# Merging the residual row's layernorm statistics into the per-batch variance and power operations on the Pool engine, moving the x_dev product to the Scalar engine, and reordering the Vector step

A Trainium2 kernel in raw Bass, reviewed for correctness before it was run.

## The reference

~~~python
import numpy as np
import jax
import jax.numpy as jnp
def _softmax(x, axis=-1):
    return jax.nn.softmax(x, axis=axis)
def _gelu(x):
    return jax.nn.gelu(x, approximate=True)
def _silu(x):
    return jax.nn.silu(x)
def _sigmoid(x):
    return jax.nn.sigmoid(x)
def _layernorm(x, axis=-1, eps=1e-05):
    m = jnp.mean(x, axis=axis, keepdims=True)
    v = jnp.var(x, axis=axis, keepdims=True)
    return (x - m) / jnp.sqrt(v + eps)
def _scatter_add(tgt, idx, src, axis=0):
    return tgt.at[idx].add(src)
def _segment_sum(src, seg, n):
    return jax.ops.segment_sum(src, seg, n)
kernel_name = 'mk_xattn_ffn_d1_seqx_r4_4ace4d'
def setup_inputs(seed: int=0):
    np.random.seed(seed)
    _w = jnp.asarray
    def _rec_inputs():
        import jax
        import jax.numpy as jnp
        _rk = jax.random.key(seed)
        x = -0.0003929 + 0.9999 * jax.random.normal(jax.random.fold_in(_rk, 1), (32, 100, 256), jnp.float32)
        _lenS = 100 - jax.random.randint(jax.random.fold_in(_rk, 7), (32,), 0, max(1, 100 // 4) + 1, jnp.int32)
        _lenS2 = 361 - jax.random.randint(jax.random.fold_in(_rk, 8), (32,), 0, max(1, 361 // 4) + 1, jnp.int32)
        _ctx_768P = jax.random.normal(jax.random.fold_in(_rk, 11), (32, 16, 192), jnp.float32)
        _ctx_768c = jax.random.dirichlet(jax.random.fold_in(_rk, 511), 0.3 * jnp.ones((16,), jnp.float32), (32, 361))
        _ctx_768t = jnp.einsum('bsk,bkd->bsd', _ctx_768c, _ctx_768P)
        _ctx_768t = _ctx_768t * jax.lax.rsqrt(jnp.mean(jnp.square(_ctx_768t)) + 1e-12) * 0.953939
        ctx_768 = -7.36909e-05 + 0.999899 * (_ctx_768t + 0.3 * jax.random.normal(jax.random.fold_in(_rk, 611), (32, 361, 192), jnp.float32))
        return (x, ctx_768)
    x, ctx_768 = _rec_inputs()
    def _L0_xattn_setup():
        import jax, jax.numpy as jnp
        import numpy as np
        EPS = 1e-05
        def layernorm(x, g, b):
            mu = jnp.mean(x, axis=-1, keepdims=True)
            var = jnp.mean(jnp.square(x - mu), axis=-1, keepdims=True)
            return (x - mu) * jax.lax.rsqrt(var + EPS) * g + b
        key = jax.random.key(seed)
        ks = jax.random.split(key, 12)
        B, L1, L2 = (8, 512, 512)
        D1, D2, E = (256, 192, 256)
        s1, s2, se = (D1 ** (-0.5), D2 ** (-0.5), E ** (-0.5))
        return {'modality1': jax.random.normal(ks[0], (B, L1, D1), jnp.float32), 'modality2': jax.random.normal(ks[1], (B, L2, D2), jnp.float32), 'ln1_g': jnp.ones((D1,), jnp.float32), 'ln1_b': jnp.zeros((D1,), jnp.float32), 'ln2_g': jnp.ones((D2,), jnp.float32), 'ln2_b': jnp.zeros((D2,), jnp.float32), 'Wq': jax.random.normal(ks[2], (D1, E), jnp.float32) * s1, 'bq': jax.random.normal(ks[3], (E,), jnp.float32) * 0.01, 'Wk': jax.random.normal(ks[4], (D2, E), jnp.float32) * s2, 'bk': jax.random.normal(ks[5], (E,), jnp.float32) * 0.01, 'Wv': jax.random.normal(ks[6], (D2, E), jnp.float32) * s2, 'bv': jax.random.normal(ks[7], (E,), jnp.float32) * 0.01, 'Wo': jax.random.normal(ks[8], (E, D1), jnp.float32) * se, 'bo': jax.random.normal(ks[9], (D1,), jnp.float32) * 0.01}
    _L0_xattn_all = _L0_xattn_setup()
    _L0_xattn_in = {k: v for k, v in _L0_xattn_all.items() if k in ('ln1_g', 'ln1_b', 'ln2_g', 'ln2_b', 'Wq', 'bq', 'Wk', 'bk', 'Wv', 'bv', 'Wo', 'bo')}
    del _L0_xattn_all
    def _L0_ffn_setup():
        import jax, jax.numpy as jnp
        import numpy as np
        B, S, DIM = (4, 512, 256)
        INTER = int(int(DIM * 4) * 0.25)
        E = 32 - 1
        K = 4 - 1
        def _gelu(t):
            return jax.nn.gelu(t, approximate=False)
        key = jax.random.key(seed)
        ks = jax.random.split(key, 12)
        s = 0.02
        return {'x': jax.random.normal(ks[0], (B, S, DIM), jnp.float32), 'ws1': jax.random.normal(ks[1], (DIM, INTER), jnp.float32) * s, 'bs1': jnp.zeros((INTER,), jnp.float32), 'ws2': jax.random.normal(ks[2], (INTER, DIM), jnp.float32) * s, 'bs2': jnp.zeros((DIM,), jnp.float32), 'We1': jax.random.normal(ks[3], (E, DIM, INTER), jnp.float32) * s, 'Be1': jnp.zeros((E, INTER), jnp.float32), 'We2': jax.random.normal(ks[4], (E, INTER, DIM), jnp.float32) * s, 'Be2': jnp.zeros((E, DIM), jnp.float32), 'Wr': jax.random.normal(ks[5], (DIM, E), jnp.float32) * s, 'br': jnp.zeros((E,), jnp.float32)}
    _L0_ffn_all = _L0_ffn_setup()
    _L0_ffn_in = {k: v for k, v in _L0_ffn_all.items() if k in ('ws1', 'bs1', 'ws2', 'bs2', 'We1', 'Be1', 'We2', 'Be2', 'Wr', 'br')}
    del _L0_ffn_all
    return {'x': x, 'ctx_768': ctx_768, 'L0_xattn_ln1_g': _L0_xattn_in['ln1_g'], 'L0_xattn_ln1_b': _L0_xattn_in['ln1_b'], 'L0_xattn_ln2_g': _L0_xattn_in['ln2_g'], 'L0_xattn_ln2_b': _L0_xattn_in['ln2_b'], 'L0_xattn_Wq': _L0_xattn_in['Wq'], 'L0_xattn_bq': _L0_xattn_in['bq'], 'L0_xattn_Wk': _L0_xattn_in['Wk'], 'L0_xattn_bk': _L0_xattn_in['bk'], 'L0_xattn_Wv': _L0_xattn_in['Wv'], 'L0_xattn_bv': _L0_xattn_in['bv'], 'L0_xattn_Wo': _L0_xattn_in['Wo'], 'L0_xattn_bo': _L0_xattn_in['bo'], 'L0_ffn_ws1': _L0_ffn_in['ws1'], 'L0_ffn_bs1': _L0_ffn_in['bs1'], 'L0_ffn_ws2': _L0_ffn_in['ws2'], 'L0_ffn_bs2': _L0_ffn_in['bs2'], 'L0_ffn_We1': _L0_ffn_in['We1'], 'L0_ffn_Be1': _L0_ffn_in['Be1'], 'L0_ffn_We2': _L0_ffn_in['We2'], 'L0_ffn_Be2': _L0_ffn_in['Be2'], 'L0_ffn_Wr': _L0_ffn_in['Wr'], 'L0_ffn_br': _L0_ffn_in['br']}
def reference(x, ctx_768, L0_xattn_ln1_g, L0_xattn_ln1_b, L0_xattn_ln2_g, L0_xattn_ln2_b, L0_xattn_Wq, L0_xattn_bq, L0_xattn_Wk, L0_xattn_bk, L0_xattn_Wv, L0_xattn_bv, L0_xattn_Wo, L0_xattn_bo, L0_ffn_ws1, L0_ffn_bs1, L0_ffn_ws2, L0_ffn_bs2, L0_ffn_We1, L0_ffn_Be1, L0_ffn_We2, L0_ffn_Be2, L0_ffn_Wr, L0_ffn_br):
    import jax
    import jax.numpy as jnp
    def _L0_xattn_ref(modality1, modality2, ln1_g, ln1_b, ln2_g, ln2_b, Wq, bq, Wk, bk, Wv, bv, Wo, bo):
        import jax, jax.numpy as jnp
        import numpy as np
        EPS = 1e-05
        def layernorm(x, g, b):
            mu = jnp.mean(x, axis=-1, keepdims=True)
            var = jnp.mean(jnp.square(x - mu), axis=-1, keepdims=True)
            return (x - mu) * jax.lax.rsqrt(var + EPS) * g + b
        E = Wq.shape[1]
        scaling = E ** (-0.5)
        x1 = layernorm(modality1, ln1_g, ln1_b)
        x2 = layernorm(modality2, ln2_g, ln2_b)
        q = x1 @ Wq + bq
        k = x2 @ Wk + bk
        v = x2 @ Wv + bv
        scores = jnp.einsum('bqe,bke->bqk', q, k) * scaling
        attn = jax.nn.softmax(scores, axis=-1)
        ctx = jnp.einsum('bqk,bke->bqe', attn, v)
        return ctx @ Wo + bo
    def _L0_ffn_ref(x, ws1, bs1, ws2, bs2, We1, Be1, We2, Be2, Wr, br):
        import jax, jax.numpy as jnp
        import numpy as np
        B, S, DIM = (4, 512, 256)
        INTER = int(int(DIM * 4) * 0.25)
        E = 32 - 1
        K = 4 - 1
        def _gelu(t):
            return jax.nn.gelu(t, approximate=False)
        shared = _gelu(x @ ws1 + bs1) @ ws2 + bs2
        aff = jax.nn.softmax(x @ Wr + br, axis=-1)
        vals, idx = jax.lax.top_k(aff, K)
        gates = jnp.sum(jax.nn.one_hot(idx, E, dtype=x.dtype) * vals[..., None], axis=-2)
        gates_e = jnp.moveaxis(gates, -1, 0)
        def step(acc, p):
            W1, B1, W2, B2, g = p
            h = _gelu(x @ W1 + B1)
            return (acc + g[..., None] * (h @ W2 + B2), None)
        routed, _ = jax.lax.scan(step, jnp.zeros_like(x), (We1, Be1, We2, Be2, gates_e))
        return shared + routed + x
    x = x + _L0_xattn_ref(_layernorm(x, axis=-1), ctx_768, L0_xattn_ln1_g, L0_xattn_ln1_b, L0_xattn_ln2_g, L0_xattn_ln2_b, L0_xattn_Wq, L0_xattn_bq, L0_xattn_Wk, L0_xattn_bk, L0_xattn_Wv, L0_xattn_bv, L0_xattn_Wo, L0_xattn_bo)
    x = x + _L0_ffn_ref(_layernorm(x, axis=-1), L0_ffn_ws1, L0_ffn_bs1, L0_ffn_ws2, L0_ffn_bs2, L0_ffn_We1, L0_ffn_Be1, L0_ffn_We2, L0_ffn_Be2, L0_ffn_Wr, L0_ffn_br)
    return x
_drawn_inputs = setup_inputs
def setup_inputs(seed=0):
    import zlib
    import numpy as np
    out = dict(_drawn_inputs(seed))
    spreads = {'L0_xattn_ln1_g': (1.0, 0.2),
     'L0_xattn_ln1_b': (0.0, 0.43),
     'L0_xattn_ln2_g': (1.0, 0.2),
     'L0_xattn_ln2_b': (0.0, 0.1),
     'L0_ffn_bs1': (0.0, 0.8),
     'L0_ffn_bs2': (0.0, 0.281),
     'L0_ffn_Be1': (0.0, 0.8),
     'L0_ffn_Be2': (0.0, 0.8),
     'L0_ffn_br': (0.0, 0.8)}
    factors = {'L0_xattn_bq': 8.0,
     'L0_xattn_bk': 64.0,
     'L0_xattn_bv': 6.722,
     'L0_xattn_bo': 6.322,
     'L0_ffn_We1': 8.0,
     'L0_ffn_We2': 8.0,
     'L0_ffn_Wr': 8.0,
     'L0_ffn_ws1': 3.004}
    for name, (base, spread) in spreads.items():
        noise = np.random.default_rng([zlib.crc32(name.encode()), seed]).standard_normal(out[name].shape)
        drawn = base * np.exp(spread * noise) if base else spread * noise
        out[name] = jnp.asarray(drawn.astype(out[name].dtype))
    for name, factor in factors.items():
        out[name] = (out[name] * factor).astype(out[name].dtype)
    return out
~~~

## The kernel before

This version passed the check below.

Parts that the change does not touch are left out, as marked.

~~~python
import concourse.bass as bass
from concourse import mybir
from contextlib import ExitStack
F32 = mybir.dt.float32
BF16 = mybir.dt.bfloat16
I32 = mybir.dt.int32
U32 = mybir.dt.uint32
ALU = mybir.AluOpType
ACT = mybir.ActivationFunctionType
AX = mybir.AxisListType
P = 128
B, LQ, LK = 32, 100, 361
D1, D2, E = 256, 192, 256
NE, TOP = 31, 3
INTER = 256
EPS = 1e-5
SCALE = float(E) ** -0.5
D2B = D2 - P
D2C = D2B + 1
KT = [P, P, LK - 2 * P]
TOKENS = B * LQ
TILES = TOKENS // P
S_E = 8
CAP = TOKENS + P
ROUTED_TILES = (TOKENS * TOP - NE) // P + NE
LIST_END = TOKENS + NE * CAP
FULL_FIRST = (TOKENS * TOP - NE * (P - 1) + P - 1) // P
REC = NE + 8
RQ = D2 + 1
QX = D2C + NE
RA, RB = D1 + 1, D1 + 1 + NE
OW = RB + NE
WHO, EXPS, SUM, TOKEN = D1, D1 + TOP, D1 + 2 * TOP, D1 + 2 * TOP + 1
ROW = TOKEN + 1
SLOTS = 4
class At:
# ... lines 37 to 49 left out
    def turn(self, m, k=0):
        assert self.r // m + k >= 0
        return self.r // m + k if self.fixed else self.j * (self.n // m) + (self.r // m + k)
def alone(eng):
    eng.nop(nofuse=True)
def walk(eng, step, lo, hi, n, head=0, tail=0):
    for i in range(lo, lo + head):
        step(At(0, i, n))
    passes = (hi - lo - head - tail) // n
    assert passes > 0, (lo, hi, n, head, tail)
    with eng.Fori(0, passes) as j:
        for r in range(lo + head, lo + head + n):
            step(At(j, r, n))
    for i in range(lo + head + n * passes, hi):
        step(At(0, i, n))
FIRST = [(P * t) // LQ for t in range(TILES)]
LAST = [min(B - 1, (P * t + P - 1) // LQ) for t in range(TILES)]
EARLY1, EARLY2 = 23, 18
GROUPS = [(8, 11), (0, 1), (11, 14), (1, 3), (14, 17), (3, 5), (17, 20), (5, 7), (20, 23), (7, 8), (23, 25)]
def starts(i):
    return FIRST.index(i) if i in FIRST else None
def ends(i):
    return LAST.index(i) if i in LAST else None
def batch(i):
    return i if 0 <= i < B else None
def ended(i):
    return sum(1 for b in LAST if b <= i)
def program(nc, x, ctx_t, cols, rows, wqt, wkt, wvt, wo, bo, w1, be1, w2, b2, wr, br, out):
    xs = nc.dram_tensor("expert_rows_in", [LIST_END + P, ROW], F32, kind="Internal").ap()
    sums = [nc.dram_tensor(f"sum{k}", [TOKENS + P, D1], F32, kind="Internal").ap() for k in range(3)]
    flat_x = x.rearrange("b t d -> (b t) d")
    flat_out = out.rearrange("b t d -> (b t) d")
    stack = ExitStack()
    with stack:
        def sb(name, shape, dt=F32):
            return stack.enter_context(nc.sbuf_tensor(name, shape, dt))
        def ring(n, name, shape, dt=F32):
            return [sb(f"{name}{i}", shape, dt) for i in range(n)]
        def two(name, shape, dt=F32):
            return ring(2, name, shape, dt)
        def sems(*names):
            return [stack.enter_context(nc.semaphore(n)) for n in names]
        XS = 6
        NT = ROUTED_TILES
        W = XS
# ... lines 95 to 108 left out
        bank = [stack.enter_context(nc.psum_tensor(f"bank{i}", [P, 512], F32)) for i in range(8)]
# ... lines 110 to 129 left out
        ones_f = w2_all[:, 16, 0:P]
        cols_s = sb("cols_s", [P, 16])
        g1_s, b1_s, bq_s, bk_s, bv_s = (cols_s[:, 2 * k:2 * k + 2] for k in range(5))
        g2_0, g2_1, b2_0, b2_1 = cols_s[:, 10:11], cols_s[0:D2C, 11:12], cols_s[:, 12:13], cols_s[0:D2B, 13:14]
        bo_c = cols_s[:, 14:16]
        uq = sb("uq", [P, 2])
        fold_q = sb("fold_q", [P, 2, RQ + NE])
        centred = fold_q[:, :, RQ:RQ + NE]
        fold_o0, fold_o1 = sb("fold_o0", [P, OW]), sb("fold_o1", [QX, OW])
        fold_t = wqt_s[:, :, 0:RQ]
        qs0, qs1 = sb("qs0", [P, 2]), sb("qs1", [QX, 2])
        x_dev = sb("x_dev", [P, 8])
        x_part, logit_part = two("x_part", [P, NE]), two("logit_part", [P, NE])
        wr_s, br_s = sb("wr_s", [P, 2, NE]), sb("br_s", [P, NE])
        mhalf, eps_cols = sb("mhalf", [P, 4]), sb("eps_cols", [P, 4])
        c6, x6, mv, rs = two("c6", [P, 3, 6]), two("x6", [P, 6]), two("mv", [P, 4, 2]), two("rs", [P, 2, 4])
        r6, rmv, rrs = two("r6", [P, 6]), two("rmv", [P, 2]), two("rrs", [P, 2])
        negmax, negtop, rinv, rsum = two("negmax", [LQ, 1]), two("negtop", [P, 1]), two("rinv", [P, 1]), two("rsum", [P, 1])
        rec, idx8, exps = two("rec", [P, REC]), two("idx8", [P, 8], U32), two("exps", [P, NE])
        picks, mask = two("picks", [P, TOP, NE]), two("mask", [P, NE], BF16)
        slotf, slotp, slot = two("slotf", [P, NE]), two("slotp", [P, TOP, NE]), ring(SLOTS, "slot", [P, TOP], I32)
        xt = ring(XS, "xt", [P, ROW])
        y_sb = ring(XS, "y_sb", [P, D1])
        h_sb, resid = xt[0:SLOTS], y_sb[0:SLOTS]
        xtt, up, w1b = two("xtt", [P, 2 * P]), two("up", [P, 2 * P]), two("w1b", [P, 2 * INTER])
        cnt_i, cnt_s = sb("cnt_i", [P, 2, NE], I32), sb("cnt_s", [P, 2, NE], I32)
        ntile, cum, below, unit = (sb(n, [P, 2 * NE]) for n in ("ntile", "cum", "below", "unit"))
        own_full = sb("own_full", [P, NE])
        tcol = sb("tcol", [P, 8])
        diag = sb("diag", [P, 3, NT], BF16)
        table, tile_e = sb("table", [1, 2, NT], I32), sb("tile_e", [P, NT])
        row0 = sb("row0", [1, 2, NT])
        token = ring(XS, "token", [P, 1], I32)
        own_exp, gate, inverse = two("own_exp", [P, TOP]), two("gate", [P, 1]), two("inverse", [P, 1])
        part0, part1 = w1_all[:, 0:TILES, 0:D1], w1_all[:, 0:TILES, D1:2 * D1]
        part2 = w2_all[:, 0:TILES, 0:D1]
# ... lines 166 to 194 left out
        (h_transposed, h_t_copied, logit_sum, top_vals, neg_made, top_idx, idx_float, picks_made, mask_made,
         msum_made, meta_made, rank_made, slot_sum, slot_picks, slots_made, rsum_made, gates_made) = sems(
            "h_transposed", "h_t_copied", "logit_sum", "top_vals", "neg_made", "top_idx", "idx_float",
            "picks_made", "mask_made", "msum_made", "meta_made", "rank_made", "slot_sum", "slot_picks", "slots_made",
            "rsum_made", "gates_made")
        (counts_made, late_steps, pads_ready, pads_out, pool_pads_out, diag_made, table_spread, table_made, gates_transposed,
         gates_t_copied, spare_ready) = sems(
            "counts_made", "late_steps", "pads_ready", "pads_out", "pool_pads_out", "diag_made", "table_spread", "table_made",
            "gates_transposed", "gates_t_copied", "spare_ready")
        tile_in = sems(*[f"tile_in{s}" for s in range(XS)])
        added = sems("added0", "added1", "added2")
        (tile_transposed, tile_t_copied, w1_ready, up_made, act_made, down_made, y_made, token_ready, picked,
         inverse_made, gate_made) = sems(
            "tile_transposed", "tile_t_copied", "w1_ready", "up_made", "act_made", "down_made", "y_made", "token_ready",
            "picked", "inverse_made", "gate_made")
        rows_in = sems(*[f"rows_in{g}" for g in range(len(GROUPS))])
        third_in = sems(*[f"third_in{g}" for g in range(len(GROUPS))])
        sum_made, final_made, final_out = sems("sum_made", "final_made", "final_out")
        MADE = 24
        IDENT_MADE = 4
        LATE = 21
        STEPS = range(-2, B + 5)
        w1_order, w2_order = list(range(EARLY1)), list(range(EARLY2))
        FILL_STEP = 24
        EXPERT_DMAS = EARLY1 + EARLY2 + 8
        PADS_SP, PADS_POOL = range(0, 20), range(20, NE)
        final_at, n_final = {}, 0
        for lo, hi in GROUPS:
            if lo < S_E:
                n_final += 1
                for t in range(lo, hi):
                    final_at[t] = n_final
            else:
                for t in range(lo, hi):
                    n_final += 1
                    final_at[t] = n_final
        late_tiles = [t for lo, hi in GROUPS if lo >= S_E for t in range(lo, hi)]
        def cut(t):
            return slice(t * P, t * P + P)
        def of_batch(b):
            return slice(b * LQ, b * LQ + LQ)
        def table_entry(eng, t, col, top):
            return eng.value_load(table[0:1, col:col + 1, t.r:t.r + 1].rearrange("a b c -> a (b c)"),
                                  min_val=0 if col == 0 else TOKENS, max_val=top)
        def pad_start(eng, e):
            return eng.value_load(pad_row[0:1, e:e + 1], min_val=TOKENS, max_val=LIST_END - P)
        def adds(t, back=0):
            return t.turn(3, 1 - back // 3) * 16
        block = stack.enter_context(nc.Block())
        @block.sync
        def _(sp):
            def load_ctx(b):
                if b >= SLOTS:
                    sp.wait_ge(ctx_norm, b + 1 - SLOTS)
                    alone(sp)
                sp.dma_start(c_sb[b % SLOTS], ctx_t[b].rearrange("p (t d) -> p t d", d=D2)).then_inc(c_in[b % SLOTS], 16)
            def load_x(t):
                if t >= 8:
                    sp.wait_ge(resid_made, t - 7)
                    alone(sp)
                sp.dma_start(x_sb[t % 8], flat_x[cut(t), :]).then_inc(x_in[t % 8], 16)
            sp.dma_start(wk_aug[:, :, 0:D2], wkt.rearrange("(c p) e -> p c e", p=P)).then_inc(query_weights_in, 16)
# ... lines 257 to 264 left out
            def step(i):
# ... lines 266 to 269 left out
                if i == FILL_STEP:
                    sp.wait_ge(made, MADE)
                    alone(sp)
                    sp.dma_start(sums[2].rearrange("(k p) n -> p k n", p=P),
                                 pad_rows[:, 0:D1].unsqueeze(1).to_broadcast([P, TILES + 1, D1])).then_inc(spare_ready, 16)
                    for k in range(2):
                        sp.dma_start(sums[k][TOKENS:TOKENS + P, :], pad_rows[:, 0:D1]).then_inc(spare_ready, 16)
# ... lines 277 to 290 left out
                if t is not None:
                    sp.wait_ge(h_made, t + 1)
                    alone(sp)
                    sp.dma_start(sums[0][cut(t), :], resid[t % SLOTS][:, :]).then_inc(base_out[t % SLOTS], 16)
                    sp.dma_start(sums[1][cut(t), :], h_sb[t % SLOTS][:, 0:D1]).then_inc(h_out[t % SLOTS], 16)
            def late1(lo, hi):
                sp.dma_start(w1_all[:, lo:hi, :], w1[lo:hi].rearrange("e p n -> p e n")).then_inc(expert_in, 16)
            def late2(lo, hi):
                sp.dma_start(w2_all[:, lo:hi, :], w2[lo:hi].rearrange("e p n -> p e n")).then_inc(expert_in, 16)
            def late_weights(i):
# ... lines 301 to 311 left out
                if i == B + 1:
                    sp.wait_ge(scores_made, B)
                    sp.wait_ge(x_transposed, TILES)
                    alone(sp)
                    late2(22, 26)
# ... lines 317 to 319 left out
                if i == B + 2:
                    sp.wait_ge(mix_made, B)
                    sp.wait_ge(q_made, TILES)
                    alone(sp)
                    late2(26, 31)
                    late1(27, 31)
            for i in STEPS:
                step(i)
                late_weights(i)
            sp.wait_ge(resid_made, TILES)
            alone(sp)
            late1(23, 24)
# ... lines 332 to 334 left out
            for s in range(SLOTS):
                sp.wait_ge(scattered[s], len(range(s, TILES, SLOTS)) * TOP * 16)
                sp.wait_ge(h_out[s], len(range(s, TILES, SLOTS)) * 16)
            sp.wait_ge(table_made, 1)
            def load(t):
# ... lines 340 to 366 left out
        def _(pool):
            n = [0]
            def const(ins):
                n[0] += 1
                ins.then_inc(made, 1)
                return n[0]
            const(pool.memset(mhalf[:, :], -0.5))
            const(pool.memset(ident[:, :], 0.0))
            k = const(pool.memset(tri[:, :], 1.0))
            pool.wait_ge(made, k)
            k = const(pool.affine_select(out=ident[:, :], in_=ident[:, :], compare_op=ALU.not_equal, fill=1.0,
                                         base=0, pattern=[[-1, P]], channel_multiplier=1))
            assert k == IDENT_MADE, k
            const(pool.memset(eps_cols[:, 0:3], EPS))
            const(pool.memset(eps_cols[:, 3:4], EPS * EPS / (1.0 + EPS)))
            for s in range(SLOTS):
                const(pool.memset(z[s][:, :, D2:D2 + 1], 1.0))
            const(pool.affine_select(out=tri[:, :], in_=tri[:, :], compare_op=ALU.is_gt, fill=0.0,
                                     base=0, pattern=[[1, P]], channel_multiplier=-1))
            const(pool.memset(ones_f, 1.0))
            const(pool.memset(msum[0][:, :], 0.0))
            const(pool.memset(b2_all[:, :, :], 0.0))
            const(pool.memset(ones[:, :], 1.0))
            const(pool.iota(iota_e[:, :], pattern=[[1, NE]], base=0, channel_multiplier=0,
                            allow_small_or_imprecise_dtypes=True))
            const(pool.iota(iota_slot[:, :], pattern=[[CAP, NE]], base=TOKENS, channel_multiplier=0,
                            allow_small_or_imprecise_dtypes=True))
            const(pool.iota(tile_no[:, :], pattern=[[0, 1]], base=0, channel_multiplier=1,
                            allow_small_or_imprecise_dtypes=True))
            const(pool.memset(pad_rows[:, 0:SUM], 0.0))
            const(pool.memset(pad_rows[:, SUM:SUM + 1], 1.0))
            const(pool.iota(pad_rows[:, TOKEN:TOKEN + 1], pattern=[[0, 1]], base=TOKENS, channel_multiplier=1,
                            allow_small_or_imprecise_dtypes=True))
            const(pool.iota(token_no[:, :], pattern=[[P, TILES]], base=0, channel_multiplier=1,
                            allow_small_or_imprecise_dtypes=True))
            const(pool.memset(gates_all[:, 0:TILES, NE:NE + 1], 1.0))
            k = const(pool.memset(gates_all[:, TILES:28, :], 0.0))
            assert k == MADE, k
            pool.wait_ge(made, MADE)
            alone(pool)
            def step(i):
                t = ends(i - 3)
                if t is not None:
                    s = t % 2
                    pool.wait_ge(resid_stats, t + 1)
                    pool.tensor_tensor(rrs[s][:, 0:1], rmv[s][:, 1:2], eps_cols[:, 0:1], ALU.add).then_inc(resid_var, 1)
                    pool.wait_ge(resid_var, t + 1)
                    pool.tensor_tensor(rrs[s][:, 1:2], rrs[s][:, 0:1], mhalf[:, 0:1], ALU.pow).then_inc(resid_rstd, 1)
                b = batch(i + 2)
                if b is not None:
                    s = b % 2
                    pool.wait_ge(ctx_stats, b + 1)
                    pool.tensor_tensor(rs[s][:, 0, :], mv[s][:, :, 1], eps_cols[:, :], ALU.add).then_inc(ctx_var, 1)
                    pool.wait_ge(ctx_var, b + 1)
                    pool.tensor_tensor(rs[s][:, 1, :], rs[s][:, 0, :], mhalf[:, :], ALU.pow).then_inc(ctx_rstd, 1)
                    x = starts(b)
                    if x is not None:
                        pool.wait_ge(ctx_rstd, b + 1)
                        if x >= 8:
                            pool.wait_ge(x_part_made, x - 7)
                        pool.tensor_tensor(x_dev[:, x % 8:x % 8 + 1], rs[s][:, 0, 3:4], rs[s][:, 1, 3:4], ALU.mult).then_inc(x_dev_made, 1)
                t = ends(i - 4)
                if t is not None and t < TILES - 1:
                    s = t % 2
                    pool.wait_ge(mask_made, t + 1)
                    if t >= 1:
                        pool.wait_ge(rank_made, t)
                        pool.wait_ge(msum_made, t)
                    pool.tensor_tensor(msum[1 - s][:, :], msum[s][:, :], mask[s][:, :], ALU.add).then_inc(msum_made, 1)
                t = ends(i - 5)
                if t is not None:
                    s4 = t % SLOTS
                    pool.wait_ge(slots_made, t + 1)
                    pool.wait_ge(meta_made, t + 1)
                    alone(pool)
                    for k in range(TOP):
                        pool.indirect_dma_start(xs, bass.IndirectOffsetOnAxis(ap=slot[s4][:, k:k + 1], axis=0),
                                                h_sb[s4][:, :], None).then_inc(scattered[s4], 16)
            pool.wait_ge(made, MADE)
            for i in STEPS:
                step(i)
            pool.wait_ge(pads_ready, 1)
            for s in range(SLOTS):
                pool.wait_ge(base_out[s], len(range(s, TILES, SLOTS)) * 16)
                pool.wait_ge(h_out[s], len(range(s, TILES, SLOTS)) * 16)
            pool.wait_ge(spare_ready, 48)
            def add(t):
# ... lines 454 to 467 left out
        def _(act):
# ... lines 469 to 472 left out
            act.activation(negtop[0][:, :], mhalf[:, 0:1], ACT.Exp)
            act.wait_ge(made, MADE)
            act.wait_ge(aug_ready, 2)
            alone(act)
            act.dma_start(br_s[:, :], br.partition_broadcast(P)).then_inc(small_in, 16)
            act.dma_start(b1_all[:, :, :], be1).then_inc(small_in, 16)
            act.wait_ge(cols_in, 16 * 2)
# ... lines 480 to 485 left out
            def step(i):
                t = starts(i)
                if t is not None:
                    act.wait_ge(x_transposed, t + 1)
                    if t >= 2:
                        act.wait_ge(q_made, t - 1)
                    act.activation(z1t[t % 2], z1_ps, ACT.Copy).then_inc(x_t_copied, 1)
                b = batch(i)
                if b is not None:
# ... lines 495 to 498 left out
                    act.activation(zt0[s], zt_ps0[:, 0:LK], ACT.Copy)
                    act.activation(zt1[s], zt_ps1[0:D2C, 0:LK], ACT.Copy).then_inc(ctx_t_copied, 1)
                b = batch(i - 2)
                if b is not None:
# ... lines 503 to 507 left out
                    act.activation(probs_t[s][0:KT[2], 2, :], probs_ps[0:KT[2], 2 * LQ:3 * LQ],
                                   ACT.Copy).then_inc(probs_t_copied, 1)
                t = ends(i - 5)
                if t is not None:
# ... lines 512 to 519 left out
                    act.activation(h_sb[s4][:, EXPS:EXPS + TOP], rec[s][:, NE:NE + TOP], ACT.Exp, bias=negtop[s][:, 0:1])
                    act.activation(h_sb[s4][:, TOKEN:TOKEN + 1], token_no[:, t:t + 1], ACT.Copy).then_inc(meta_made, 1)
                b = batch(i - 2)
                if b is not None:
# ... lines 524 to 526 left out
                if b is not None:
# ... lines 528 to 531 left out
                    act.activation(probs[s], bank[s][0:LQ, 0:LK], ACT.Exp, bias=negmax[s][:, 0:1]).then_inc(probs_made, 1)
                b = batch(i - 2)
                if b is not None:
                    act.wait_ge(mix_made, b + 1)
                    act.activation(tok[0:D2C, 1, of_batch(b)], mix2_ps[0:D2C, :], ACT.Copy).then_inc(mix_copied, 1)
                t = starts(i)
                if t is not None:
                    if t == 0:
                        act.wait_ge(qs_ready, 1)
                    act.wait_ge(q_made, t + 1)
                    act.activation(tok[:, 0, cut(t)], q_ps[:, 0:P], ACT.Identity, bias=qs0[:, 1:2], scale=qs0[:, 0:1])
                    act.activation(tok[0:QX, 1, cut(t)], q_ps[0:QX, P:2 * P], ACT.Identity, bias=qs1[:, 1:2],
                                   scale=qs1[:, 0:1]).then_inc(q_copied, 1)
                t = ends(i - 5)
                if t is not None:
                    act.wait_ge(h_transposed, t + 1)
                    act.activation(tok[:, :, cut(t)], h_ps.rearrange("p (c q) -> p c q", c=2), ACT.Copy).then_inc(h_t_copied, 1)
                t = ends(i - 4)
                if t is not None:
                    act.wait_ge(top_vals, t + 1)
                    act.activation(negtop[t % 2][:, :], rec[t % 2][:, NE:NE + 1], ACT.Copy, scale=-1.0).then_inc(neg_made, 1)
            def gelu(u, e):
                s = u.slot(2)
                act.wait_ge(up_made, u.count(1))
                if u.has(2):
                    act.wait_ge(down_made, u.count(-1))
                for m in range(2):
                    ins = act.activation(up[s][:, m * P:m * P + P], up_ps[s][:, m * P:m * P + P], ACT.Gelu,
                                         bias=b1_all[:, e, m:m + 1].rearrange("p o n -> p (o n)"))
                ins.then_inc(act_made, 1)
            def gelu_shared(u):
                gelu(At(0, u, W), bass.ds(NE, 1))
            for i in STEPS:
                if i == B + 1:
                    act.wait_ge(gates_transposed, 4)
                    act.activation(gates_t[:, 0:4, :].rearrange("p g q -> p (g q)"), bank[6][:, :], ACT.Copy).then_inc(gates_t_copied, 1)
                step(i)
                if i == B + 1:
                    gelu_shared(0)
                    gelu_shared(1)
            for u in range(2, S_E):
                gelu_shared(u)
                if u == 7:
                    act.wait_ge(gates_transposed, 7)
                    act.activation(gates_t[:, 4:7, :].rearrange("p g q -> p (g q)"), bank[7][:, 0:3 * P],
                                   ACT.Copy).then_inc(gates_t_copied, 1)
            def copy_t(t):
                s = t.slot(2)
                act.wait_ge(tile_transposed, t.count(1))
                act.wait_ge(up_made, t.count(S_E - 1))
                act.activation(xtt[s][:, :], tile_ps[s], ACT.Copy).then_inc(tile_t_copied, 1)
            def routed(t):
                copy_t(t.back(-1))
                e = bass.ds(table_entry(act, t, 0, NE - 1), 1)
# ... lines 586 to 595 left out
        def _(dve):
            def step(i):
                new, met, rated = batch(i + 2), batch(i + 1), batch(i - 1)
                new_x, met_x = starts(i + 2), starts(i + 1)
                mixed, routed, ranked = ends(i - 3), ends(i - 4), ends(i - 5)
                if new is not None:
                    dve.wait_ge(c_in[new % SLOTS], (new // SLOTS + 1) * 16)
                    for k in range(3):
                        ins = dve.bn_stats(c6[new % 2][:, k, :], c_sb[new % SLOTS][:, k, :])
                    ins.then_inc(ctx_stat6, 1)
                if mixed is not None:
                    m2, m4 = mixed % 2, mixed % SLOTS
                    dve.wait_ge(attn_made, mixed + 1)
                    dve.reciprocal(rinv[m2][:, :], attn_ps[:, D1:D1 + 1]).then_inc(rinv_made, 1)
                    dve.wait_ge(x_dev_made, mixed + 1)
                    dve.tensor_scalar(x_part[m2][:, :], attn_ps[:, RB:RB + NE], x_dev[:, mixed % 8:mixed % 8 + 1], None,
                                      ALU.mult).then_inc(x_part_made, 1)
                if routed is not None:
                    r2, r4 = routed % 2, routed % SLOTS
                    dve.wait_ge(resid_rstd, routed + 1)
                    if routed >= 2:
                        dve.wait_ge(meta_made, routed - 1)
                    dve.scalar_tensor_tensor(rec[r2][:, 0:NE], logit_part[r2][:, :], rrs[r2][:, 1:2], br_s[:, :], ALU.mult,
                                             ALU.add).then_inc(logit_sum, 1)
                if mixed is not None:
                    dve.wait_ge(rinv_made, mixed + 1)
                    if mixed >= SLOTS:
                        dve.wait_ge(base_out[m4], (mixed // SLOTS) * 16)
                    dve.scalar_tensor_tensor(resid[m4][:, :], attn_ps[:, 0:D1], rinv[m2][:, 0:1], x_sb[mixed % 8], ALU.mult,
                                             ALU.add).then_inc(resid_made, 1)
                    dve.wait_ge(x_part_made, mixed + 1)
                    dve.scalar_tensor_tensor(logit_part[m2][:, :], attn_ps[:, RA:RA + NE], rinv[m2][:, 0:1], x_part[m2][:, :],
                                             ALU.mult, ALU.add).then_inc(parts_read, 1)
                if routed is not None:
                    dve.wait_ge(logit_sum, routed + 1)
                    alone(dve)
                    dve.max(rec[r2][:, NE:NE + 8], rec[r2][:, 0:NE]).then_inc(top_vals, 1)
                if mixed is not None:
                    dve.wait_ge(resid_made, mixed + 1)
                    dve.bn_stats(r6[m2][:, :], resid[m4][:, :]).then_inc(resid_stat6, 1)
                if rated is not None:
                    s = rated % 2
                    dve.wait_ge(scores_made, rated + 1)
                    dve.tensor_reduce(negmax[s][:, :], bank[s][0:LQ, 0:LK], AX.X, ALU.max, negate=True).then_inc(rowmax_made, 1)
                if mixed is not None:
                    dve.wait_ge(resid_stat6, mixed + 1)
                    alone(dve)
                    dve.bn_aggr(rmv[m2][:, :], r6[m2][:, :]).then_inc(resid_stats, 1)
                if routed is not None:
                    dve.wait_ge(top_vals, routed + 1)
                    alone(dve)
                    dve.max_index(idx8[r2][:, :], rec[r2][:, NE:NE + 8], rec[r2][:, 0:NE]).then_inc(top_idx, 1)
                if met is not None:
                    s, s4 = met % 2, met % SLOTS
                    dve.wait_ge(ctx_rstd, met + 1)
                    if met >= SLOTS:
                        dve.wait_ge(mix_made, met + 1 - SLOTS)
                    for k in range(3):
                        ins = dve.tensor_scalar(z[s4][:, k, 0:D2], c_sb[s4][:, k, :], mv[s][:, k, 0:1],
                                                rs[s][:, 1, k:k + 1], ALU.subtract, ALU.mult)
                    ins.then_inc(ctx_norm, 1)
                if routed is not None:
                    if routed >= SLOTS:
                        o = routed - SLOTS
                        dve.wait_ge(h_out[r4], (o // SLOTS + 1) * 16)
                        dve.wait_ge(scattered[r4], (o // SLOTS + 1) * 16 * TOP)
                        dve.wait_ge(h_transposed, o + 1)
                    dve.wait_ge(top_idx, routed + 1)
                    dve.tensor_copy(h_sb[r4][:, WHO:WHO + TOP], idx8[r2][:, 0:TOP]).then_inc(idx_float, 1)
                if ranked is not None:
                    k2, k4 = ranked % 2, ranked % SLOTS
                    dve.wait_ge(rank_made, ranked + 1)
                    dve.tensor_tensor(slotf[k2][:, :], rank_ps, iota_slot[:, :], ALU.add).then_inc(slot_sum, 1)
                if met_x is not None:
# ... lines 670 to 672 left out
                    dve.tensor_scalar(z1[met_x % 2], x_sb[met_x % 8], mv[s][:, 3, 0:1], rs[s][:, 1, 3:4],
                                      ALU.subtract, ALU.mult).then_inc(x_norm, 1)
                if routed is not None:
                    dve.wait_ge(idx_float, routed + 1)
                    dve.tensor_tensor(picks[r2][:, :, :], iota_e[:, :].unsqueeze(1).to_broadcast([P, TOP, NE]),
                                      h_sb[r4][:, WHO:WHO + TOP].unsqueeze(2).to_broadcast([P, TOP, NE]),
# ... lines 679 to 684 left out
                if new_x is not None:
                    dve.wait_ge(x_in[new_x % 8], (new_x // 8 + 1) * 16)
                    dve.bn_stats(x6[new_x % 2][:, :], x_sb[new_x % 8]).then_inc(x_stat6, 1)
                if routed is not None:
                    dve.wait_ge(picks_made, routed + 1)
                    if routed >= 2:
                        dve.wait_ge(msum_made, routed - 1)
                        dve.wait_ge(gates_made, routed - 1)
                    with nc.allow_low_precision(reason="zeros and ones"):
                        dve.tensor_reduce(mask[r2][:, :], picks[r2][:, :, :].rearrange("p k e -> p e k"), AX.X,
# ... lines 695 to 701 left out
                if new is not None:
                    n2 = new % 2
                    dve.wait_ge(ctx_stat6, new + 1)
                    if new_x is not None:
                        dve.wait_ge(x_stat6, new_x + 1)
                    alone(dve)
                    if new_x is not None:
                        dve.bn_aggr(mv[n2][:, 3, :], x6[new_x % 2][:, :])
                    for k in range(3):
                        ins = dve.bn_aggr(mv[n2][:, k, :], c6[n2][:, k, :])
                    ins.then_inc(ctx_stats, 1)
                if ranked is not None:
                    dve.wait_ge(meta_made, ranked + 1)
                    dve.reciprocal(rsum[k2][:, :], h_sb[k4][:, SUM:SUM + 1]).then_inc(rsum_made, 1)
                if routed is not None:
                    dve.tensor_scalar(h_sb[r4][:, 0:D1], resid[r4][:, :], rmv[r2][:, 0:1], rrs[r2][:, 1:2], ALU.subtract,
                                      ALU.mult).then_inc(h_made, 1)
                if ranked is not None:
                    dve.wait_ge(rsum_made, ranked + 1)
                    dve.scalar_tensor_tensor(gates_all[:, ranked, 0:NE], exps[k2][:, :], rsum[k2][:, 0:1], mask[k2][:, :],
                                             ALU.mult, ALU.mult).then_inc(gates_made, 1)
            def evac_shared(u):
                dve.wait_ge(down_made, u + 1)
                dve.tensor_copy(tok[:, :, cut(u)], down_ps[u % 2].rearrange("p (c q) -> p c q", c=2)).then_inc(y_made, 1)
            steps = [0]
            def late(ins):
                steps[0] += 1
                ins.then_inc(late_steps, 1)
                dve.wait_ge(late_steps, steps[0])
            late(dve.memset(unit[:, :], 1.0))
            dve.wait_ge(made, MADE)
            dve.wait_ge(cols_in, 16 * 2)
            dve.memset(g2_1[D2B:D2C, :], 1.0).then_inc(dve_chain, 1)
# ... lines 735 to 852 left out
            for s in range(SLOTS):
                dve.wait_ge(base_out[s], len(range(s, TILES, SLOTS)) * 16)
            for u in range(S_E - 2, S_E):
                fetch_w1(At(0, u - S_E + 2, W))
# ... lines 857 to 878 left out
        def _(pe):
# ... lines 880 to 897 left out
            for k in range(22):
                pe.matmul(bank[6][:, 0:P], ident[:, :], ident[:, :], start=True, stop=True)
            pe.wait_ge(made, MADE)
            pe.wait_ge(router_in, 16)
            for c in range(2):
# ... lines 903 to 923 left out
            def step(i):
# ... lines 925 to 993 left out
                if t is not None:
                    pe.wait_ge(mix_copied, LAST[t] + 1)
                    if t == 0:
                        pe.wait_ge(folds_ready, 2)
# ... lines 998 to 1020 left out
            def down_shared(u, t, to):
                s = u % 2
                pe.wait_ge(act_made, u + 1)
                pe.wait_ge(gates_t_copied, 1 if t < 16 else 2)
                for m in range(2):
                    pe.matmul(to, up[s][:, m * P:m * P + P], w2_all[:, NE, m * D1:(m + 1) * D1], start=(m == 0), stop=False)
# ... lines 1027 to 1032 left out
            def turn_gates(lo, hi, to):
                pe.wait_ge(gates_made, min(TILES, 4 * hi))
                for g in range(lo, hi):
                    pe.transpose(to[:, (g - lo) * P:(g - lo + 1) * P], gates_all[:, 4 * g:4 * g + 4, :].rearrange("p k e -> p (k e)"),
                                 ident[:, :]).then_inc(gates_transposed, 1)
            for i in STEPS:
                if i == B + 1:
                    pe.wait_ge(q_copied, TILES)
                    pe.wait_ge(shared_in, 32)
                    turn_gates(0, 4, bank[6])
# ... lines 1043 to 1064 left out
                if i == B + 2:
                    up_shared(2, 2)
                    early(1)
            pe.wait_ge(slot_sum, TILES)
            pe.matmul(count_ps, ones[:, :], mask[(TILES - 1) % 2][:, :], start=True, stop=False)
            pe.matmul(count_ps, ones[:, :], msum[(TILES - 1) % 2][:, :], start=False, stop=True).then_inc(counts_made, 1)
            up_shared(3, 3)
            early(2)
# ... lines 1073 to 1075 left out
            pe.wait_ge(mix_copied, B)
            pe.wait_ge(h_t_copied, TILES)
            pe.matmul(table_ps, ones[:, :], diag[:, :, :].rearrange("p k t -> p (k t)"), start=True, stop=True).then_inc(table_spread, 1)
            up_shared(5, 5)
            early(4)
            pe.wait_ge(parts_read, TILES)
            turn_gates(4, 7, bank[7])
            for u in range(6, S_E):
# ... lines 1084 to 1139 left out
def kernel(**inputs):
# ... lines 1141 to 1172 left out
    for name, a in arrays.items():
        a = np.ascontiguousarray(a)
        given[f"in_{name}"] = a
        args.append(nc.dram_tensor(f"in_{name}", a.shape, mybir.dt.from_np(a.dtype), kind="ExternalInput").ap())
    args.append(nc.dram_tensor("out_0", (B, LQ, D1), F32, kind="ExternalOutput").ap())
# ... lines 1178 to 1181 left out
~~~

## The change

Each step ran two separate add-and-power pairs on the Pool engine, one for the context and x statistics and one for the residual tile that is finishing. The change gives `mv` and `rs` a fifth column for the residual, so that one pair serves both, and keeps a separate pair only for the last tiles (`ALONE`), whose step has no batch left. The product for `x_dev` moves to the Scalar engine as a scaled copy. The router's logits move behind the row maximum in the Vector step, so the later arrival of the residual's rstd does not hold the softmax back.

~~~diff
--- before.py
+++ after.py
@@ -69,8 +69,9 @@
 def starts(i):
     return FIRST.index(i) if i in FIRST else None
 def ends(i):
     return LAST.index(i) if i in LAST else None
+ALONE = [t for t in range(TILES) if LAST[t] + 5 >= B]
 def batch(i):
     return i if 0 <= i < B else None
 def ended(i):
     return sum(1 for b in LAST if b <= i)
@@ -140,11 +141,11 @@
         qs0, qs1 = sb("qs0", [P, 2]), sb("qs1", [QX, 2])
         x_dev = sb("x_dev", [P, 8])
         x_part, logit_part = two("x_part", [P, NE]), two("logit_part", [P, NE])
         wr_s, br_s = sb("wr_s", [P, 2, NE]), sb("br_s", [P, NE])
-        mhalf, eps_cols = sb("mhalf", [P, 4]), sb("eps_cols", [P, 4])
-        c6, x6, mv, rs = two("c6", [P, 3, 6]), two("x6", [P, 6]), two("mv", [P, 4, 2]), two("rs", [P, 2, 4])
-        r6, rmv, rrs = two("r6", [P, 6]), two("rmv", [P, 2]), two("rrs", [P, 2])
+        mhalf, eps_cols = sb("mhalf", [P, 5]), sb("eps_cols", [P, 5])
+        c6, x6, mv, rs = two("c6", [P, 3, 6]), two("x6", [P, 6]), two("mv", [P, 5, 2]), two("rs", [P, 2, 5])
+        r6 = two("r6", [P, 6])
         negmax, negtop, rinv, rsum = two("negmax", [LQ, 1]), two("negtop", [P, 1]), two("rinv", [P, 1]), two("rsum", [P, 1])
         rec, idx8, exps = two("rec", [P, REC]), two("idx8", [P, 8], U32), two("exps", [P, NE])
         picks, mask = two("picks", [P, TOP, NE]), two("mask", [P, NE], BF16)
         slotf, slotp, slot = two("slotf", [P, NE]), two("slotp", [P, TOP, NE]), ring(SLOTS, "slot", [P, TOP], I32)
@@ -209,9 +210,9 @@
             "picked", "inverse_made", "gate_made")
         rows_in = sems(*[f"rows_in{g}" for g in range(len(GROUPS))])
         third_in = sems(*[f"third_in{g}" for g in range(len(GROUPS))])
         sum_made, final_made, final_out = sems("sum_made", "final_made", "final_out")
-        MADE = 24
+        MADE = 25
         IDENT_MADE = 4
         LATE = 21
         STEPS = range(-2, B + 5)
         w1_order, w2_order = list(range(EARLY1)), list(range(EARLY2))
@@ -235,8 +236,13 @@
             return slice(b * LQ, b * LQ + LQ)
         def table_entry(eng, t, col, top):
             return eng.value_load(table[0:1, col:col + 1, t.r:t.r + 1].rearrange("a b c -> a (b c)"),
                                   min_val=0 if col == 0 else TOKENS, max_val=top)
+        def rated_wait(eng, t):
+            if t in ALONE:
+                eng.wait_ge(resid_rstd, ALONE.index(t) + 1)
+            else:
+                eng.wait_ge(ctx_rstd, LAST[t] + 6)
         def pad_start(eng, e):
             return eng.value_load(pad_row[0:1, e:e + 1], min_val=TOKENS, max_val=LIST_END - P)
         def adds(t, back=0):
             return t.turn(3, 1 - back // 3) * 16
@@ -378,8 +384,9 @@
                                          base=0, pattern=[[-1, P]], channel_multiplier=1))
             assert k == IDENT_MADE, k
             const(pool.memset(eps_cols[:, 0:3], EPS))
             const(pool.memset(eps_cols[:, 3:4], EPS * EPS / (1.0 + EPS)))
+            const(pool.memset(eps_cols[:, 4:5], EPS))
             for s in range(SLOTS):
                 const(pool.memset(z[s][:, :, D2:D2 + 1], 1.0))
             const(pool.affine_select(out=tri[:, :], in_=tri[:, :], compare_op=ALU.is_gt, fill=0.0,
                                      base=0, pattern=[[1, P]], channel_multiplier=-1))
@@ -404,28 +411,22 @@
             assert k == MADE, k
             pool.wait_ge(made, MADE)
             alone(pool)
             def step(i):
-                t = ends(i - 3)
-                if t is not None:
-                    s = t % 2
+                t, b, s = ends(i - 3), batch(i + 2), i % 2
+                n = 4 if t is None else 5
+                if b is not None:
+                    pool.wait_ge(ctx_stats, b + 1)
+                    if b >= 2:
+                        pool.wait_ge(x_dev_made, sum(1 for f in FIRST if f <= b - 2))
+                    pool.tensor_tensor(rs[s][:, 0, 0:n], mv[s][:, 0:n, 1], eps_cols[:, 0:n], ALU.add).then_inc(ctx_var, 1)
+                    pool.wait_ge(ctx_var, b + 1)
+                    pool.tensor_tensor(rs[s][:, 1, 0:n], rs[s][:, 0, 0:n], mhalf[:, 0:n], ALU.pow).then_inc(ctx_rstd, 1)
+                elif t is not None:
                     pool.wait_ge(resid_stats, t + 1)
-                    pool.tensor_tensor(rrs[s][:, 0:1], rmv[s][:, 1:2], eps_cols[:, 0:1], ALU.add).then_inc(resid_var, 1)
-                    pool.wait_ge(resid_var, t + 1)
-                    pool.tensor_tensor(rrs[s][:, 1:2], rrs[s][:, 0:1], mhalf[:, 0:1], ALU.pow).then_inc(resid_rstd, 1)
-                b = batch(i + 2)
-                if b is not None:
-                    s = b % 2
-                    pool.wait_ge(ctx_stats, b + 1)
-                    pool.tensor_tensor(rs[s][:, 0, :], mv[s][:, :, 1], eps_cols[:, :], ALU.add).then_inc(ctx_var, 1)
-                    pool.wait_ge(ctx_var, b + 1)
-                    pool.tensor_tensor(rs[s][:, 1, :], rs[s][:, 0, :], mhalf[:, :], ALU.pow).then_inc(ctx_rstd, 1)
-                    x = starts(b)
-                    if x is not None:
-                        pool.wait_ge(ctx_rstd, b + 1)
-                        if x >= 8:
-                            pool.wait_ge(x_part_made, x - 7)
-                        pool.tensor_tensor(x_dev[:, x % 8:x % 8 + 1], rs[s][:, 0, 3:4], rs[s][:, 1, 3:4], ALU.mult).then_inc(x_dev_made, 1)
+                    pool.tensor_tensor(rs[s][:, 0, 4:5], mv[s][:, 4:5, 1], eps_cols[:, 4:5], ALU.add).then_inc(resid_var, 1)
+                    pool.wait_ge(resid_var, ALONE.index(t) + 1)
+                    pool.tensor_tensor(rs[s][:, 1, 4:5], rs[s][:, 0, 4:5], mhalf[:, 4:5], ALU.pow).then_inc(resid_rstd, 1)
                 t = ends(i - 4)
                 if t is not None and t < TILES - 1:
                     s = t % 2
                     pool.wait_ge(mask_made, t + 1)
@@ -545,8 +546,15 @@
                 t = ends(i - 5)
                 if t is not None:
                     act.wait_ge(h_transposed, t + 1)
                     act.activation(tok[:, :, cut(t)], h_ps.rearrange("p (c q) -> p c q", c=2), ACT.Copy).then_inc(h_t_copied, 1)
+                x = starts(i + 1)
+                if x is not None:
+                    act.wait_ge(ctx_rstd, i + 2)
+                    if x >= 8:
+                        act.wait_ge(x_part_made, x - 7)
+                    met = rs[(i + 1) % 2]
+                    act.activation(x_dev[:, x % 8:x % 8 + 1], met[:, 0, 3:4], ACT.Copy, scale=met[:, 1, 3:4]).then_inc(x_dev_made, 1)
                 t = ends(i - 4)
                 if t is not None:
                     act.wait_ge(top_vals, t + 1)
                     act.activation(negtop[t % 2][:, :], rec[t % 2][:, NE:NE + 1], ACT.Copy, scale=-1.0).then_inc(neg_made, 1)
@@ -609,15 +617,8 @@
                     dve.reciprocal(rinv[m2][:, :], attn_ps[:, D1:D1 + 1]).then_inc(rinv_made, 1)
                     dve.wait_ge(x_dev_made, mixed + 1)
                     dve.tensor_scalar(x_part[m2][:, :], attn_ps[:, RB:RB + NE], x_dev[:, mixed % 8:mixed % 8 + 1], None,
                                       ALU.mult).then_inc(x_part_made, 1)
-                if routed is not None:
-                    r2, r4 = routed % 2, routed % SLOTS
-                    dve.wait_ge(resid_rstd, routed + 1)
-                    if routed >= 2:
-                        dve.wait_ge(meta_made, routed - 1)
-                    dve.scalar_tensor_tensor(rec[r2][:, 0:NE], logit_part[r2][:, :], rrs[r2][:, 1:2], br_s[:, :], ALU.mult,
-                                             ALU.add).then_inc(logit_sum, 1)
                 if mixed is not None:
                     dve.wait_ge(rinv_made, mixed + 1)
                     if mixed >= SLOTS:
                         dve.wait_ge(base_out[m4], (mixed // SLOTS) * 16)
@@ -625,23 +626,31 @@
                                              ALU.add).then_inc(resid_made, 1)
                     dve.wait_ge(x_part_made, mixed + 1)
                     dve.scalar_tensor_tensor(logit_part[m2][:, :], attn_ps[:, RA:RA + NE], rinv[m2][:, 0:1], x_part[m2][:, :],
                                              ALU.mult, ALU.add).then_inc(parts_read, 1)
-                if routed is not None:
-                    dve.wait_ge(logit_sum, routed + 1)
-                    alone(dve)
-                    dve.max(rec[r2][:, NE:NE + 8], rec[r2][:, 0:NE]).then_inc(top_vals, 1)
                 if mixed is not None:
                     dve.wait_ge(resid_made, mixed + 1)
                     dve.bn_stats(r6[m2][:, :], resid[m4][:, :]).then_inc(resid_stat6, 1)
                 if rated is not None:
                     s = rated % 2
                     dve.wait_ge(scores_made, rated + 1)
                     dve.tensor_reduce(negmax[s][:, :], bank[s][0:LQ, 0:LK], AX.X, ALU.max, negate=True).then_inc(rowmax_made, 1)
+                if routed is not None:
+                    r2, r4 = routed % 2, routed % SLOTS
+                    rated_wait(dve, routed)
+                    rp = (i - 1) % 2
+                    if routed >= 2:
+                        dve.wait_ge(meta_made, routed - 1)
+                    dve.scalar_tensor_tensor(rec[r2][:, 0:NE], logit_part[r2][:, :], rs[rp][:, 1, 4:5], br_s[:, :], ALU.mult,
+                                             ALU.add).then_inc(logit_sum, 1)
+                if routed is not None:
+                    dve.wait_ge(logit_sum, routed + 1)
+                    alone(dve)
+                    dve.max(rec[r2][:, NE:NE + 8], rec[r2][:, 0:NE]).then_inc(top_vals, 1)
                 if mixed is not None:
                     dve.wait_ge(resid_stat6, mixed + 1)
                     alone(dve)
-                    dve.bn_aggr(rmv[m2][:, :], r6[m2][:, :]).then_inc(resid_stats, 1)
+                    dve.bn_aggr(mv[i % 2][:, 4, :], r6[m2][:, :]).then_inc(resid_stats, 1)
                 if routed is not None:
                     dve.wait_ge(top_vals, routed + 1)
                     alone(dve)
                     dve.max_index(idx8[r2][:, :], rec[r2][:, NE:NE + 8], rec[r2][:, 0:NE]).then_inc(top_idx, 1)
@@ -713,9 +722,9 @@
                 if ranked is not None:
                     dve.wait_ge(meta_made, ranked + 1)
                     dve.reciprocal(rsum[k2][:, :], h_sb[k4][:, SUM:SUM + 1]).then_inc(rsum_made, 1)
                 if routed is not None:
-                    dve.tensor_scalar(h_sb[r4][:, 0:D1], resid[r4][:, :], rmv[r2][:, 0:1], rrs[r2][:, 1:2], ALU.subtract,
+                    dve.tensor_scalar(h_sb[r4][:, 0:D1], resid[r4][:, :], mv[rp][:, 4, 0:1], rs[rp][:, 1, 4:5], ALU.subtract,
                                       ALU.mult).then_inc(h_made, 1)
                 if ranked is not None:
                     dve.wait_ge(rsum_made, ranked + 1)
                     dve.scalar_tensor_tensor(gates_all[:, ranked, 0:NE], exps[k2][:, :], rsum[k2][:, 0:1], mask[k2][:, :],
~~~

## The check

The check is the build for the chip, then a run in the instruction-level simulator with its race detector on. The run must end, and the outputs must be finite and agree with the reference within bounds. The ways it can end:

A. it passes
B. a data race: two accesses to the same memory (SBUF, PSUM or DRAM) that nothing orders, a PSUM bank conflict among them
C. a semaphore race: a wait that different increments can meet, or an increment or clear that is not ordered with a wait and can change what the wait sees
D. deadlock or hang: instructions wait on each other for ever, whether the build finds the cycle, the simulator stops, or the run times out
E. NaN or inf turns up in an output or on the way
F. wrong values: finite, but they differ from the reference by more than the check allows
G. a read of memory that was never written or still holds another tile's data, or an access out of bounds
H. the build refuses the kernel: no space, an operand or instruction that the hardware rules do not allow, or a check of the builder such as low-precision accumulation
I. the chip stops the program with an error

## The review, before the run

**Which tiles take which path.** `LAST` ends …, 25, 26, 28, 29, 30, 31 for tiles 19 to 24, so `ALONE` is [21, 22, 23, 24]. Pool handles tile t at step `LAST[t]+3` with b = `LAST[t]+5`. Tile 20 gets b = 31 and tile 21 gets none, which matches `LAST[t] + 5 >= B`. The `resid_var` and `resid_rstd` increments number four, and the waits use `ALONE.index(t) + 1`, so 1 to 4. For the others `rated_wait` asks for `ctx_rstd >= LAST[t]+6`, which is b+1. The largest is 32 for tile 20, and there are 32 increments.

**mv column 4.** The Vector engine writes `mv[i % 2][:, 4, :]` in step i, before that step's last `bn_aggr` raises `ctx_stats`. Pool's wait on `ctx_stats` for b+1 therefore covers it by Vector order, as it already does for columns 0 to 3. In the tail Pool waits on `resid_stats`. The next write to that slot is at step i+2. Step i+1 has already waited on `ctx_rstd` through `met`, or on `resid_rstd`, so Pool's read is over. The mean is read in step i+1 through `rp = (i - 1) % 2`, the right slot.

**rs.** Pool rewrites `rs[s]` two steps later, behind `ctx_stats` of b+1. That increment follows every Vector read of the slot in the previous step, the `h_made` instruction included. In the tail `resid_stats` of the current step plays this part. The Scalar engine is the new reader of column 3. Pool waits for `x_dev_made` to reach the number of `FIRST` entries up to b-2, which covers all the tiles whose product came from the slot's previous or earlier contents. The maximum is 24, at b = 31, of 25 increments.

**x_dev.** At Scalar step i, x = `starts(i + 1)`. The wait `ctx_rstd >= i+2` and the slot `(i + 1) % 2` both name b = i+1. Row 0 is safe to read because the power operation waits on `ctx_var` first. Reuse of the eight columns is held by `x_part_made >= x - 7`. The product is unchanged: input times a per-partition scale, which the Trainium skill's ScalarE page gives as a legal pointer operand.

**Deadlock.** This deserves the least trust, because Pool step i now waits on Scalar step i-1. That Scalar step needs `ctx_rstd` from Pool step i-2. Its other work needs Vector and PE results from about step i-1, and the Vector step i-1 needs Pool step i-2. Every circuit goes back in steps. At the start, Scalar step -1 waits on `ctx_rstd >= 1`, which Scalar step 0 already needed through `x_transposed`. Pool step 0 then waits for one product, from Scalar step -1. `qs_ready` was already needed for the first scores.

**Reordered Vector code.** The mixed block now writes `logit_part[m2]` before the routed block reads `logit_part[r2]`. In one step mixed is routed+1, so the parities differ. `r2`, `r4` and `rp` are assigned before their first visible use. The row maximum no longer sits behind a Pool wait in its own step, and nothing shown that produces scores waits on `logit_sum` or `top_vals` of that step.

**Constants.** `mhalf` is filled whole and `eps_cols[:, 4:5]` has its own memset. Counting the `const` calls gives 25, and `IDENT_MADE` still falls on the fourth. Column 3 of `mv` is written for b = 0 and b = 1, so neither slot is read unwritten. Pool reads column 4 only when n is 5, just after its write.

**Numerics and space.** Epsilon and exponent for the residual are as before. SBUF grows by 8 bytes per partition before any padding.

What remains is the omitted code: a leftover use of `rmv`, `rrs` or an old `resid_rstd` count, or a builder rule on `ACT.Copy` with a tensor scale. The shown code gives no sign of any of them.

Chances: A 86%, B 4%, C 1%, D 4%, E 0.5%, F 1.5%, G 0.5%, H 2%, I 0.5%.

Forecast: A.

## The result

The version passed the check. It also gave the right result on a Trainium2 chip.

## Why

The version passed the check and was right on a chip. The points below are read from the printed code. No run with a part left out is shown, so each broken variant is marked as not run.

**The split of tiles.** Tile t's residual statistics reach Pool at step `LAST[t] + 3`, where `batch(i + 2)` is `LAST[t] + 5`. Tile 20 ends in batch 26, so it shares the operation of b = 31. Tile 21 ends in batch 28 and would need b = 33, which does not exist. `ALONE = [t for t in range(TILES) if LAST[t] + 5 >= B]` therefore holds tiles 21 to 24.

The same condition picks the semaphore on both sides. Pool raises `ctx_rstd` or `resid_rstd`, and `rated_wait` asks for `LAST[t] + 6` or `ALONE.index(t) + 1`. Keeping the old `resid_rstd, routed + 1` would have hung on tile 0, since that semaphore now first rises for tile 21, at step 31, and only four times in all (not run). A wait of `LAST[t] + 5` would have been met by the previous batch, leaving the logits' read of `rs` column 4 without that order; the later `met` wait of the same step would still have come before the read for `h_made` (not run).

**Column 4 of `mv`.** In step i the Vector engine issues `dve.bn_aggr(mv[i % 2][:, 4, :], r6[m2][:, :])` before the `bn_aggr` that raises `ctx_stats` for b = i + 2. Pool's single wait on `ctx_stats` thus covers the context, x and residual columns.

The slot agrees because i and i + 2 have the same parity. The reader one step later uses `rp = (i - 1) % 2`. With the tile's own parity, `r2`, it would sometimes have read another slot: tile 0 is aggregated at step 4, slot 0, but tile 3 at step 8, also slot 0 (not run).

**Reuse of `rs`.** Pool overwrites `rs[s]` two steps after filling it. Its Vector readers, `met` and the routed tile, are in the step before the overwrite. They come ahead of the `ctx_stats` increment, or in the tail the `resid_stats` increment, that Pool waits for.

The Scalar engine is a new reader that this wait does not cover. The line `pool.wait_ge(x_dev_made, sum(1 for f in FIRST if f <= b - 2))` covers it. At b = 31 it asks for 24 of 25 increments. Without it the overwrite would have had no direct order against the Scalar read (not run). In the tail Pool writes only column 4, which the Scalar code shown does not read.

**The new wait circle.** Scalar code at step i - 1 waits on `ctx_rstd` for b = i, which Pool raises at step i - 2. Pool at step i then waits for the `x_dev` product of that Scalar step. Both edges go back at least one step, so these two alone close no cycle; the waits ahead of them in each engine's program order are partly in omitted lines, and the run that ended settles those. The `x_part_made >= x - 7` wait is also met early: for x = 8 the Scalar step is 9, and tile 0's `x_part` is made at Vector step 4.

**Reordered Vector code.** The mixed tile's `logit_part` is now written ahead of the routed tile's read. When both exist in one step, `mixed` is `routed + 1`, so they use different buffers.

**Constants.** Column 4 has its own epsilon, `eps_cols[:, 4:5]`, and `MADE` rises to 25 with it. Column 3 keeps its different epsilon. Leaving out that memset, with `MADE` kept at 24 so that `assert k == MADE` holds, would have put unwritten memory into every residual rstd (not run).

The evidence does not settle whether the change made the kernel faster, nor which of these orders are also given by other waits.

## On a chip

A simulator pass leaves open whether real engine timing exposes an order that the code does not enforce. The Trainium skill's page "VectorE: DVE Perf Modes" reports stale reads between consecutive Vector operations without a semaphore. Here the residual's mean and rstd, in column 4 of `mv` and `rs`, are read by the Vector engine only after `rated_wait`, and the chip run gave the right result.

## The review in hindsight

The forecast was right. The deciding step was pairing each merged semaphore with its step arithmetic: "Tile 20 gets b = 31 and tile 21 gets none", and then checking that `rated_wait` asks for the increment that really carries column 4.

The second deciding step was treating the Scalar engine as a new reader of `rs` and finding the `x_dev_made` wait that holds Pool back, with its maximum of 24 of 25 increments.

The deadlock argument was sound but brief. It said Scalar's other work needs Vector and PE results "from about step i-1", which is not a count. The counted edges, `ctx_rstd` from Pool step i - 2 and the product from Scalar step i - 1, close no circle by themselves; the waits ahead of them in Scalar's program order were not counted.

## What to carry to other kernels

When two computations are merged into one instruction, recompute every wait that counted the old increments, and check that the producer's branch and the consumer's branch split at the same trip. When a read moves to another engine, look for a new wait that protects the buffer's next overwrite, because the waits that covered the old engine's read need not cover the new reader. Then follow that wait round its circle, with the waits ahead of it in each engine's program order, and check that each circle as a whole goes back in steps.
